# A change to a kernel

A Trainium2 kernel in Tile for eight cores. Each change is traced through the code before it is run; then its result is given, and at the end why.

## The inputs

From the reference program:

~~~python
kernel_name = 'mk_flamingo_gated_d1_seqx_r4_825e32'
~~~

The reference program's inputs, by name, type and shape, before any split over the cores:

~~~text
x: bfloat16 [4, 512, 512]
ctx_1024: bfloat16 [4, 512, 256]
g_xattn: bfloat16 [1]
g_ffn: bfloat16 [1]
L0_xattn_Wq: bfloat16 [128, 256]
L0_xattn_bq: bfloat16 [128]
L0_xattn_Wk: bfloat16 [128, 256]
L0_xattn_bk: bfloat16 [128]
L0_ffn_W_up: bfloat16 [2048, 512]
L0_ffn_W_gate: bfloat16 [2048, 512]
L0_ffn_W_down: bfloat16 [512, 2048]
~~~

## The kernel

This version passes the check below.

~~~python
import concourse.bass as bass
import concourse.tile as tile
from concourse import mybir
from concourse.libnrt import PhysicalAddress, get_dma_mask_from_physical, logical_to_physical_core_id
F32 = mybir.dt.float32
BF16 = mybir.dt.bfloat16
U16 = mybir.dt.uint16
ALU = mybir.AluOpType
ACT = mybir.ActivationFunctionType
AX = mybir.AxisListType
ET = mybir.EngineType
G8 = [list(range(8))]
NW = 2048 * 512
def input_shard_spec():
    b = ("core_a", "core_b")
    e = ("core_a", "core_b", "hbm")
    return {
        "x": (b, "hbm", None),
        "ctx_1024": (b, None, None),
        "L0_ffn_W_up": (e, None),
        "L0_ffn_W_gate": (e, None),
        "L0_ffn_W_down": (None, e),
    }
def kernel(tc, ins, outs):
    with (
        tc.sbuf_pool(name="sb", bufs=1) as sb,
        tc.psum_pool(name="ps", bufs=1) as pp,
        tc.manual_schedule(engines={ET.PE, ET.Activation, ET.DVE, ET.Pool, ET.SP}),
    ):
        _body(tc, ins, outs, sb, pp)
def _body(tc, ins, outs, sb, pp):
    nc = tc.nc
    V, S, PE = nc.vector, nc.scalar, nc.tensor
    out = outs[0][:, :, :].flatten_outer_dims()
    x_in = ins["x"][:, :, :].flatten_outer_dims()
    ctx_in = ins["ctx_1024"][:, :, :].flatten_outer_dims()
    def T(shape, dt, name):
        return sb.tile(shape, dt, name=name)
    def PB(k, shape, dt=F32):
        return pp.tile(shape, dt, name=f"bank{k}", tag=f"bank{k}")
    wraw = T([128, 3, 1024], BF16, "wraw")
    xs = T([128, 2, 512], BF16, "xs")
    cs = T([128, 4, 256], BF16, "cs")
    wqk = T([128, 2, 256], BF16, "wqk")
    bqk = T([128, 2], BF16, "bqk")
    gg = T([128, 2], BF16, "gg")
    nc.sync.dma_start(out=cs[:], in_=ctx_in.rearrange("(t p) c -> p t c", p=128))
    nc.sync.dma_start(out=wqk[:, 0], in_=ins["L0_xattn_Wq"][:, :])
    nc.sync.dma_start(out=wqk[:, 1], in_=ins["L0_xattn_Wk"][:, :])
    nc.sync.dma_start(out=wraw[:, 0].rearrange("p (j d) -> p j d", j=2), in_=ins["L0_ffn_W_up"][:, :].rearrange("(j p) d -> p j d", p=128))
    nc.sync.dma_start(out=wraw[:, 1].rearrange("p (j d) -> p j d", j=2), in_=ins["L0_ffn_W_gate"][:, :].rearrange("(j p) d -> p j d", p=128))
    nc.sync.dma_start(out=xs[:], in_=x_in.rearrange("(t p) d -> p t d", p=128))
    nc.sync.dma_start(out=wraw[:, 2].rearrange("p (t e) -> p t e", t=4), in_=ins["L0_ffn_W_down"][:, :].rearrange("(t p) e -> p t e", p=128))
    S.preload_act_table_set("natural_log_exp_and_others")
    S.dma_start(out=bqk[:, 0:1], in_=ins["L0_xattn_bq"][:].unsqueeze(1))
    S.dma_start(out=bqk[:, 1:2], in_=ins["L0_xattn_bk"][:].unsqueeze(1))
    S.dma_start(out=gg[:, 0:1], in_=ins["g_xattn"][:].unsqueeze(0).to_broadcast([128, 1]))
    S.dma_start(out=gg[:, 1:2], in_=ins["g_ffn"][:].unsqueeze(0).to_broadcast([128, 1]))
    stat_all = T([128, 8, 2], F32, "stat_all")
    stat_d = T([128, 8, 2], F32, "stat_d")
    w_all = [[T([128, 8, 4, 128], BF16, f"w_all{m}{j}") for j in range(2)] for m in range(2)]
    wd_all = [T([128, 8, 512], BF16, f"wd_all{j}") for j in range(2)]
    o_all = [T([128, 8, 256], BF16, f"o_all{k}") for k in range(4)]
    zw = T([128, 128], BF16, "zw")
    nc.vector.memset(zw[:], 0.0)
    with tc.collective(
        replica_groups=G8,
        shared_outs=[stat_all[:], stat_d[:]] + [w_all[m][j][:] for m in range(2) for j in range(2)] + [t[:] for t in wd_all] + [t[:] for t in o_all],
        sems=12,
    ) as cc:
        def bcast(k, dst, src, pat="R p f -> S p R f"):
            n = cc.remote_dma_broadcast_einops(dst, src, remote_sem=cc.sems[k], repeat=pat)
            cc.wait_inc(cc.sems[k], n, acquire=[dst])
        ident = T([128, 128], BF16, "ident")
        V.memset(ident[:], 1.0)
        nc.gpsimd.affine_select(out=ident[:], in_=ident[:], compare_op=ALU.is_equal, fill=0.0, base=0, pattern=[[-1, 128]], channel_multiplier=1)
        onesb = T([128, 128], BF16, "onesb")
        V.memset(onesb[:], 1.0)
        invd = T([128, 128], BF16, "invd")
        V.memset(invd[:], 1.0 / 512)
        ones = T([128, 128], F32, "ones")
        V.memset(ones[:], 1.0)
        pst = T([128, 4], F32, "pst")
        V.memset(pst[:], 0.0)
        c192 = T([128, 1], F32, "c192")
        V.memset(c192[:], 192.0)
        eps = T([128, 1], F32, "eps")
        V.memset(eps[:], 1e-5)
        misc = PB(7, [128, 512])
        wmp = PB(1, [128, 128])
        def warm(n):
            for _ in range(n):
                PE.matmul(wmp[:], zw[:], zw[:], start=True, stop=True)
        warm(23)
        cT = T([128, 2, 512], BF16, "cT")
        pc = [PB(3, [128, 512], BF16), PB(4, [128, 512], BF16)]
        for c in range(2):
            for t in range(4):
                PE.transpose(pc[c][:, t * 128:(t + 1) * 128], cs[:, t, c * 128:(c + 1) * 128], ident[:])
        wqkT = T([128, 2, 2, 128], BF16, "wqkT")
        pw = PB(2, [128, 2, 2, 128], BF16)
        for m in range(2):
            for c in range(2):
                PE.transpose(pw[:, m, c], wqk[:, m, c * 128:(c + 1) * 128], ident[:])
        S.copy(cT[:, 0], pc[0][:])
        bqf = T([128, 2], F32, "bqf")
        V.tensor_copy(bqf[:], bqk[:])
        V.tensor_copy(cT[:, 1], pc[1][:])
        V.tensor_copy(wqkT[:], pw[:])
        tg = T([128, 2], F32, "tg")
        warm(7)
        qkT = T([128, 2, 512], BF16, "qkT")
        pq = [PB(5 + m, [128, 512]) for m in range(2)]
        for m in range(2):
            for c in range(2):
                PE.matmul(pq[m][:], wqkT[:, m, c], cT[:, c], start=(c == 0), stop=(c == 1))
        wabs = T([128, 3, 1024], U16, "wabs")
        wTp = [None] * 3
        def w_abs(m):
            V.tensor_scalar(out=wabs[:, m], in0=wraw[:, m].bitcast(U16), scalar1=0x7FFF, scalar2=None, op0=ALU.bitwise_and)
        def w_transpose(m, bank):
            wTp[m] = PB(bank, [128, 1024], BF16)
            for j in range(2):
                for t in range(4):
                    if m < 2:
                        src = wraw[:, m].rearrange("p (j d) -> p j d", j=2)[:, j, t * 128:(t + 1) * 128]
                    else:
                        src = wraw[:, 2].rearrange("p (t e) -> p t e", t=4)[:, t, j * 128:(j + 1) * 128]
                    PE.transpose(wTp[m][:, (j * 4 + t) * 128:(j * 4 + t + 1) * 128], src, ident[:])
        def w_sum(m):
            for k in range(8):
                PE.matmul(misc[:, m:m + 1], wabs[:, m, k * 128:(k + 1) * 128].bitcast(BF16), onesb[:, 0:1], start=(k == 0), stop=(k == 7))
        w_abs(0)
        w_abs(1)
        w_transpose(0, 0)
        w_sum(0)
        w_sum(1)
        S.activation(out=qkT[:, 0], in_=pq[0][:], func=ACT.Identity, bias=bqf[:, 0:1])
        S.activation(out=tg[:], in_=gg[:], func=ACT.Exp, scale=2.0)
        V.tensor_scalar(out=qkT[:, 1], in0=pq[1][:], scalar1=bqf[:, 1:2], scalar2=None, op0=ALU.add)
        V.tensor_copy(pst[:, 0:2], misc[:, 0:2])
        bcast(0, stat_all[:], pst[:, 0:2])
        V.tensor_scalar(out=tg[:], in0=tg[:], scalar1=1.0, scalar2=None, op0=ALU.add)
        V.reciprocal(tg[:], tg[:])
        V.tensor_scalar(out=tg[:], in0=tg[:], scalar1=-2.0, scalar2=1.0, op0=ALU.mult, op1=ALU.add)
        xsq = T([128, 512], BF16, "xsq")
        ssq = T([128, 2], F32, "ssq")
        for t in range(2):
            S.activation(out=xsq[:], in_=xs[:, t], func=ACT.Square, accum_out=ssq[:, t:t + 1])
        warm(6)
        P = T([128, 4, 512], BF16, "P")
        PT = T([128, 4, 512], BF16, "PT")
        nmx = T([128, 4], F32, "nmx")
        Z = T([128, 4], F32, "Z")
        dc = T([128, 4], F32, "dc")
        dcb = T([128, 4], BF16, "dcb")
        D = T([128, 4, 128], BF16, "D")
        pe = [None] * 4
        def energy(i):
            pe[i] = PB(3 + i, [128, 512])
            PE.matmul(pe[i][:], qkT[:, 0, i * 128:(i + 1) * 128], qkT[:, 1], start=True, stop=True)
        def rowmax(i):
            V.tensor_reduce(out=nmx[:, i:i + 1], in_=pe[i][:], axis=AX.X, op=ALU.max, negate=True)
        def expo(i):
            S.activation(out=P[:, i], in_=pe[i][:], func=ACT.Exp, bias=nmx[:, i:i + 1], accum_out=Z[:, i:i + 1])
        def recip(i):
            V.reciprocal(dc[:, i:i + 1], Z[:, i:i + 1])
        def diag(i):
            V.tensor_scalar(out=D[:, i], in0=ident[:], scalar1=dc[:, i:i + 1], scalar2=tg[:, 0:1], op0=ALU.mult, op1=ALU.mult)
            nc.gpsimd.tensor_scalar(out=dcb[:, i:i + 1], in0=dc[:, i:i + 1], scalar1=tg[:, 0:1], scalar2=1.0 / 512, op0=ALU.mult, op1=ALU.mult)
        def ptrans(i):
            pt = PB(3 + i, [128, 4, 128])
            for j in range(4):
                PE.matmul(pt[:, j], P[:, i, j * 128:(j + 1) * 128], D[:, i], start=True, stop=True)
            return pt
        def pcol(i):
            for j in range(4):
                PE.matmul(misc[:, 64 + j * 4 + i:65 + j * 4 + i], P[:, i, j * 128:(j + 1) * 128], dcb[:, i:i + 1], start=True, stop=True)
        def pevac(i, pt, eng):
            if eng is V:
                V.tensor_copy(PT[:, :, i * 128:(i + 1) * 128], pt[:])
            else:
                S.copy(PT[:, :, i * 128:(i + 1) * 128], pt[:])
        scl = T([128, 4], F32, "scl")
        inv = T([128, 4], F32, "inv")
        qa = [T([128, 512], BF16, f"qa{k}") for k in range(6)]
        qw = [T([128, 512], BF16, f"qw{k}") for k in range(6)]
        def q_round(m, j, eng):
            k = m * 2 + j
            src = wTp[m][:, j * 512:(j + 1) * 512]
            if eng is V:
                V.tensor_scalar(out=qa[k][:], in0=src, scalar1=inv[:, m:m + 1], scalar2=192.0, op0=ALU.mult, op1=ALU.add)
            else:
                S.activation(out=qa[k][:], in_=src, func=ACT.Identity, scale=inv[:, m:m + 1], bias=c192[:])
        def q_clip(m, j):
            k = m * 2 + j
            V.tensor_scalar(out=qa[k][:], in0=qa[k][:], scalar1=193.0, scalar2=191.0, op0=ALU.min, op1=ALU.max)
        def q_send(m, j):
            k = m * 2 + j
            V.tensor_scalar(out=qw[k][:], in0=qa[k][:], scalar1=192.0, scalar2=None, op0=ALU.subtract)
            dst = wd_all[j][:] if m == 2 else w_all[m][j][:].rearrange("p r t e -> p r (t e)")
            bcast(2 + k, dst, qw[k][:])
        for i in range(4):
            energy(i)
        rowmax(0)
        rowmax(1)
        expo(0)
        expo(1)
        PE.matmul(misc[:, 8:24], ones[:], stat_all[:].rearrange("p r f -> p (r f)"), start=True, stop=True)
        pxt = PB(2, [128, 4, 256], BF16)
        for t in range(2):
            for j in range(4):
                PE.transpose(pxt[:, j, t * 128:(t + 1) * 128], xs[:, t, j * 128:(j + 1) * 128], ident[:])
        rowmax(2)
        V.tensor_reduce(out=scl[:, 0:2], in_=misc[:, 8:24].rearrange("p (r f) -> p f r", r=8), axis=AX.X, op=ALU.add)
        expo(2)
        rowmax(3)
        V.tensor_scalar(out=scl[:, 0:2], in0=scl[:, 0:2], scalar1=1.0 / NW, scalar2=1e-8, op0=ALU.mult, op1=ALU.add)
        recip(0)
        V.reciprocal(inv[:, 0:2], scl[:, 0:2])
        expo(3)
        recip(1)
        q_round(0, 0, V)
        diag(0)
        q_clip(0, 0)
        diag(1)
        q_send(0, 0)
        recip(2)
        warm(16)
        pt0 = ptrans(0)
        pcol(0)
        pt1 = ptrans(1)
        pcol(1)
        xT = T([128, 4, 256], BF16, "xT")
        S.copy(xT[:], pxt[:])
        pevac(0, pt0, S)
        diag(2)
        recip(3)
        pt2 = ptrans(2)
        pcol(2)
        pevac(2, pt2, S)
        pevac(1, pt1, V)
        diag(3)
        pt3 = ptrans(3)
        pcol(3)
        mx = T([128, 2], F32, "mx")
        mxb = T([128, 2], BF16, "mxb")
        var = T([128, 2], F32, "var")
        lv = T([128, 2], F32, "lv")
        sd = T([128, 2], F32, "sd")
        R1 = T([128, 2], F32, "R1")
        e2 = T([128, 2], F32, "e2")
        ml = T([128, 2], F32, "ml")
        Ds = T([128, 2, 128], BF16, "Ds")
        De = T([128, 2, 128], BF16, "De")
        for t in range(2):
            for j in range(4):
                PE.matmul(misc[:, 128 + t:129 + t], xT[:, j, t * 128:(t + 1) * 128], invd[:, 0:1], start=(j == 0), stop=(j == 3))
        V.tensor_copy(mx[:], misc[:, 128:130])
        abb = T([128, 4], BF16, "abb")
        with nc.allow_low_precision("bf16 like the probabilities themselves"):
            V.tensor_reduce(out=abb[:], in_=misc[:, 64:80].rearrange("p (j i) -> p j i", i=4), axis=AX.X, op=ALU.add)
        V.tensor_tensor(out=var[:], in0=mx[:], in1=mx[:], op=ALU.mult)
        V.tensor_copy(mxb[:], mx[:])
        V.scalar_tensor_tensor(out=var[:], in0=ssq[:], scalar=1.0 / 512, in1=var[:], op0=ALU.mult, op1=ALU.subtract)
        pevac(3, pt3, V)
        S.activation(out=lv[:], in_=var[:], func=ACT.Ln, bias=eps[:])
        S.activation(out=sd[:], in_=lv[:], func=ACT.Exp, scale=0.5)
        for t in range(2):
            S.activation(out=Ds[:, t], in_=ident[:], func=ACT.Copy, scale=sd[:, t:t + 1])
        S.activation(out=R1[:], in_=lv[:], func=ACT.Exp, scale=-0.5)
        x2T = [None] * 4
        def xmix(i):
            x2T[i] = PB(3 + i, [128, 256])
            for j in range(4):
                PE.matmul(x2T[i][:], PT[:, j, i * 128:(i + 1) * 128], xT[:, j], start=(j == 0), stop=False)
        def xadd(i):
            for t in range(2):
                PE.matmul(x2T[i][:, t * 128:(t + 1) * 128], xs[:, t, i * 128:(i + 1) * 128], Ds[:, t], start=False, stop=(t == 1))
        xmix(0)
        pM = PB(2, [128, 256])
        for j in range(4):
            PE.matmul(pM[:], abb[:, j:j + 1].to_broadcast([128, 128]), xT[:, j], start=(j == 0), stop=False)
        xmix(1)
        xmix(2)
        for t in range(2):
            PE.matmul(pM[:, t * 128:(t + 1) * 128], mxb[:, t:t + 1].to_broadcast([128, 128]), Ds[:, t], start=False, stop=(t == 1))
        for i in range(3):
            xadd(i)
        w_transpose(1, 1)
        xmix(3)
        xadd(3)
        mean = T([128, 256], F32, "mean")
        S.copy(mean[:], pM[:])
        hT = T([128, 4, 256], BF16, "hT")
        sq = T([128, 4, 256], BF16, "sq")
        q_round(1, 0, V)
        V.tensor_scalar(out=e2[:], in0=var[:], scalar1=1e-5, scalar2=1e-5, op0=ALU.add, op1=ALU.mult)
        q_clip(1, 0)
        w_abs(2)
        q_send(1, 0)
        q_round(0, 1, V)
        w_transpose(2, 0)
        w_sum(2)
        for i in range(4):
            V.tensor_tensor(out=hT[:, i], in0=x2T[i][:], in1=mean[:], op=ALU.subtract)
            S.activation(out=sq[:, i], in_=hT[:, i], func=ACT.Square)
        for t in range(2):
            V.tensor_scalar(out=De[:, t], in0=ident[:], scalar1=e2[:, t:t + 1], scalar2=None, op0=ALU.mult)
        V.tensor_copy(pst[:, 2:3], misc[:, 2:3])
        bcast(1, stat_d[:], pst[:, 2:4])
        q_clip(0, 1)
        q_round(1, 1, V)
        q_send(0, 1)
        q_clip(1, 1)
        V.tensor_scalar(out=ml[:], in0=mx[:], scalar1=tg[:, 0:1], scalar2=None, op0=ALU.mult)
        q_send(1, 1)
        def proj(m, j, r2, bank):
            b = PB(bank, [128, 2, 256])
            for u in range(2):
                for t in range(4):
                    PE.matmul(b[:, u], w_all[m][j][:, r2 * 2 + u, t], hT[:, t], start=(t == 0), stop=(t == 3))
            return b
        ups = [proj(0, 0, 0, 3)]
        pv = PB(7, [128, 512])
        for j in range(4):
            PE.matmul(pv[:, 0:256], invd[:], sq[:, j], start=(j == 0), stop=False)
        for t in range(2):
            PE.matmul(pv[:, t * 128:(t + 1) * 128], onesb[:], De[:, t], start=False, stop=(t == 1))
        for t in range(2):
            for j in range(4):
                PE.matmul(pv[:, 256 + t:257 + t], sq[:, j, t * 128:(t + 1) * 128], invd[:, 0:1], start=(j == 0), stop=False)
            PE.matmul(pv[:, 256 + t:257 + t], De[:, t], onesb[:, 0:1], start=False, stop=True)
            for j in range(4):
                PE.matmul(pv[:, 258 + t:259 + t], xT[:, j, t * 128:(t + 1) * 128], abb[:, j:j + 1], start=(j == 0), stop=(j == 3))
        Rx = T([128, 258], F32, "Rx")
        R = Rx[:, 0:256]
        Rl = Rx[:, 256:258]
        S.activation(out=Rx[:], in_=pv[:, 0:258], func=ACT.Ln)
        S.activation(out=Rx[:], in_=Rx[:], func=ACT.Exp, scale=-0.5)
        S.preload_act_table_set("silu_and_others")
        V.tensor_tensor(out=ml[:], in0=pv[:, 258:260], in1=ml[:], op=ALU.subtract)
        V.tensor_tensor(out=ml[:], in0=ml[:], in1=R1[:], op=ALU.mult)
        V.tensor_tensor(out=ml[:], in0=ml[:], in1=mx[:], op=ALU.add)
        hid = T([128, 2, 8, 256], BF16, "hid")
        def flat(a):
            return a.rearrange("p a b -> p (a b)")
        def upscale(pu):
            su = sb.tile([128, 2, 256], F32, name="su", tag="su", bufs=3)
            V.tensor_tensor(out=su[:], in0=pu[:], in1=R.unsqueeze(1).to_broadcast([128, 2, 256]), op=ALU.mult)
            sl = sb.tile([128, 512], F32, name="sl", tag="sl", bufs=4)
            S.activation(out=sl[:], in_=flat(su[:]), func=ACT.Silu, scale=scl[:, 0:1])
            return sl
        def gated(j, r2, sl, pg):
            V.tensor_tensor(out=flat(hid[:, j, r2 * 2:r2 * 2 + 2]), in0=sl[:], in1=flat(pg[:]), op=ALU.mult)
        ups.append(proj(0, 0, 1, 4))
        ups.append(proj(0, 0, 2, 5))
        ups.append(proj(0, 0, 3, 6))
        sls = [upscale(u) for u in ups[:3]]
        gs = [proj(1, 0, 0, 1)]
        gated(0, 0, sls[0], gs[0])
        sls.append(upscale(ups[3]))
        gs.append(proj(1, 0, 1, 2))
        gated(0, 1, sls[1], gs[1])
        gs.append(proj(1, 0, 2, 3))
        gated(0, 2, sls[2], gs[2])
        PE.matmul(pv[:, 272:288], ones[:], stat_d[:].rearrange("p r f -> p (r f)"), start=True, stop=True)
        V.tensor_reduce(out=scl[:, 2:3], in_=pv[:, 272:288].rearrange("p (r f) -> p f r", r=8)[:, 0:1], axis=AX.X, op=ALU.add)
        V.tensor_scalar(out=scl[:, 2:3], in0=scl[:, 2:3], scalar1=1.0 / NW, scalar2=1e-8, op0=ALU.mult, op1=ALU.add)
        V.reciprocal(inv[:, 2:3], scl[:, 2:3])
        for j in range(2):
            q_round(2, j, V)
            q_clip(2, j)
            q_send(2, j)
        gs.append(proj(1, 0, 3, 4))
        gated(0, 3, sls[3], gs[3])
        cf = T([128, 2], F32, "cf")
        V.tensor_scalar(out=cf[:], in0=Rl, scalar1=scl[:, 1:2], scalar2=scl[:, 2:3], op0=ALU.mult, op1=ALU.mult)
        V.tensor_scalar(out=cf[:], in0=cf[:], scalar1=tg[:, 1:2], scalar2=None, op0=ALU.mult)
        pu = proj(0, 1, 0, 5)
        sl = upscale(pu)
        pg = proj(1, 1, 0, 6)
        gated(1, 0, sl, pg)
        x2 = T([128, 2, 512], F32, "x2")
        ph = PB(1, [128, 2, 512], BF16)
        for t in range(2):
            for i in range(4):
                PE.transpose(ph[:, t, i * 128:(i + 1) * 128], hT[:, i, t * 128:(t + 1) * 128], ident[:])
        for t in range(2):
            S.activation(out=x2[:, t], in_=ph[:, t], func=ACT.Identity, scale=R1[:, t:t + 1], bias=ml[:, t:t + 1])
        order = [2, 3, 4, 5, 6, 0]
        for r2 in range(1, 4):
            pu = proj(0, 1, r2, order[2 * r2 - 2])
            sl = upscale(pu)
            pg = proj(1, 1, r2, order[2 * r2 - 1])
            gated(1, r2, sl, pg)
        om = T([128, 2, 512], BF16, "om")
        for t in range(2):
            for c in range(2):
                po = PB([1, 2, 3, 4][t * 2 + c], [128, 256])
                cc_ = slice(c * 256, (c + 1) * 256)
                for j in range(2):
                    for r in range(8):
                        PE.matmul(po[:], hid[:, j, r, t * 128:(t + 1) * 128], wd_all[j][:, r, cc_], start=(j == 0 and r == 0), stop=(j == 1 and r == 7))
                V.scalar_tensor_tensor(out=om[:, t, cc_], in0=po[:], scalar=cf[:, t:t + 1], in1=x2[:, t, cc_], op0=ALU.mult, op1=ALU.add)
        outv = out.rearrange("(r t p) d -> t p r d", r=8, t=2)
        for arm in tc.SwitchCoreId([ET.Pool, ET.SP], n=256):
            rank = arm.logical % 8
            phys = [logical_to_physical_core_id(arm.logical - rank + r, arm.node_id_4, trn_type="TRN2") for r in range(8)]
            dst = PhysicalAddress.from_phys(phys[0])
            mask = [get_dma_mask_from_physical(p, phys[0]) for p in phys]
            total = sum(bin(m).count("1") for m in mask[1:])
            for t in range(2):
                for c in range(2):
                    cc_ = slice(c * 256, (c + 1) * 256)
                    k = t * 2 + c
                    if rank:
                        cc.remote_dma(
                            o_all[k][:, rank],
                            om[:, t, cc_],
                            remote_sem=cc.sems[8 + k],
                            pid=dst.pnc,
                            routing_id=dst.rid,
                            dma_engine_mask=mask[rank],
                        )
                    else:
                        nc.sync.dma_start(out=outv[t][:, 0, cc_], in_=om[:, t, cc_])
                        cc.wait_inc(cc.sems[8 + k], total, acquire=[o_all[k][:]])
                        nc.sync.dma_start(out=outv[t][:, 1:8, cc_], in_=o_all[k][:, 1:8])
~~~

## The check

Each version is built for the chip and then run in the instruction-level simulator with its race detector on. The run must end, and the outputs must be finite and agree with the reference within bounds. A version can fail by a data race, a semaphore race, a deadlock, NaN or inf, wrong values, a read of memory that it has not written, or a refusal by the build. The simulator fills memory that was never written with NaN and refuses most reads of bytes that still belong to an earlier tile. Tile gives a tile its slot at its first write; tiles of one tag take their slots in the order in which the code first writes them, while other ready work may be reordered; a deadlock over slots is found when the kernel is built.

## Change 1, to the kernel above

~~~diff
--- before.py
+++ after.py
@@ -45,17 +45,17 @@
     bqk = T([128, 2], BF16, "bqk")
     gg = T([128, 2], BF16, "gg")
     nc.sync.dma_start(out=cs[:], in_=ctx_in.rearrange("(t p) c -> p t c", p=128))
+    nc.sync.dma_start(out=wqk[:, 1], in_=ins["L0_xattn_Wk"][:, :])
     nc.sync.dma_start(out=wqk[:, 0], in_=ins["L0_xattn_Wq"][:, :])
-    nc.sync.dma_start(out=wqk[:, 1], in_=ins["L0_xattn_Wk"][:, :])
     nc.sync.dma_start(out=wraw[:, 0].rearrange("p (j d) -> p j d", j=2), in_=ins["L0_ffn_W_up"][:, :].rearrange("(j p) d -> p j d", p=128))
+    nc.sync.dma_start(out=bqk[:, 0:1], in_=ins["L0_xattn_bq"][:].unsqueeze(1))
+    nc.sync.dma_start(out=bqk[:, 1:2], in_=ins["L0_xattn_bk"][:].unsqueeze(1))
+    nc.sync.dma_start(out=xs[:], in_=x_in.rearrange("(t p) d -> p t d", p=128))
     nc.sync.dma_start(out=wraw[:, 1].rearrange("p (j d) -> p j d", j=2), in_=ins["L0_ffn_W_gate"][:, :].rearrange("(j p) d -> p j d", p=128))
-    nc.sync.dma_start(out=xs[:], in_=x_in.rearrange("(t p) d -> p t d", p=128))
+    nc.sync.dma_start(out=gg[:, 0:1], in_=ins["g_xattn"][:].unsqueeze(0).to_broadcast([128, 1]))
+    nc.sync.dma_start(out=gg[:, 1:2], in_=ins["g_ffn"][:].unsqueeze(0).to_broadcast([128, 1]))
     nc.sync.dma_start(out=wraw[:, 2].rearrange("p (t e) -> p t e", t=4), in_=ins["L0_ffn_W_down"][:, :].rearrange("(t p) e -> p t e", p=128))
     S.preload_act_table_set("natural_log_exp_and_others")
-    S.dma_start(out=bqk[:, 0:1], in_=ins["L0_xattn_bq"][:].unsqueeze(1))
-    S.dma_start(out=bqk[:, 1:2], in_=ins["L0_xattn_bk"][:].unsqueeze(1))
-    S.dma_start(out=gg[:, 0:1], in_=ins["g_xattn"][:].unsqueeze(0).to_broadcast([128, 1]))
-    S.dma_start(out=gg[:, 1:2], in_=ins["g_ffn"][:].unsqueeze(0).to_broadcast([128, 1]))
     stat_all = T([128, 8, 2], F32, "stat_all")
     stat_d = T([128, 8, 2], F32, "stat_d")
     w_all = [[T([128, 8, 4, 128], BF16, f"w_all{m}{j}") for j in range(2)] for m in range(2)]
@@ -86,7 +86,6 @@
         V.memset(c192[:], 192.0)
         eps = T([128, 1], F32, "eps")
         V.memset(eps[:], 1e-5)
-        misc = PB(7, [128, 512])
         wmp = PB(1, [128, 128])
         def warm(n):
             for _ in range(n):
@@ -98,22 +97,25 @@
             for t in range(4):
                 PE.transpose(pc[c][:, t * 128:(t + 1) * 128], cs[:, t, c * 128:(c + 1) * 128], ident[:])
         wqkT = T([128, 2, 2, 128], BF16, "wqkT")
-        pw = PB(2, [128, 2, 2, 128], BF16)
-        for m in range(2):
+        pw = [PB(2, [128, 2, 128], BF16), PB(7, [128, 2, 128], BF16)]
+        for m in (1, 0):
             for c in range(2):
-                PE.transpose(pw[:, m, c], wqk[:, m, c * 128:(c + 1) * 128], ident[:])
+                PE.transpose(pw[m][:, c], wqk[:, m, c * 128:(c + 1) * 128], ident[:])
         S.copy(cT[:, 0], pc[0][:])
+        V.tensor_copy(cT[:, 1], pc[1][:])
+        S.copy(wqkT[:, 1], pw[1][:])
+        V.tensor_copy(wqkT[:, 0], pw[0][:])
         bqf = T([128, 2], F32, "bqf")
         V.tensor_copy(bqf[:], bqk[:])
-        V.tensor_copy(cT[:, 1], pc[1][:])
-        V.tensor_copy(wqkT[:], pw[:])
         tg = T([128, 2], F32, "tg")
-        warm(7)
+        warm(6)
+        B = [5, 6, 3, 4]
         qkT = T([128, 2, 512], BF16, "qkT")
-        pq = [PB(5 + m, [128, 512]) for m in range(2)]
-        for m in range(2):
-            for c in range(2):
-                PE.matmul(pq[m][:], wqkT[:, m, c], cT[:, c], start=(c == 0), stop=(c == 1))
+        pq = [[PB(B[2 - 2 * m + n], [128, 256]) for n in range(2)] for m in range(2)]
+        for m in (1, 0):
+            for n in range(2):
+                for c in range(2):
+                    PE.matmul(pq[m][n][:], wqkT[:, m, c], cT[:, c, n * 256:(n + 1) * 256], start=(c == 0), stop=(c == 1))
         wabs = T([128, 3, 1024], U16, "wabs")
         wTp = [None] * 3
         def w_abs(m):
@@ -131,23 +133,17 @@
             for k in range(8):
                 PE.matmul(misc[:, m:m + 1], wabs[:, m, k * 128:(k + 1) * 128].bitcast(BF16), onesb[:, 0:1], start=(k == 0), stop=(k == 7))
         w_abs(0)
-        w_abs(1)
         w_transpose(0, 0)
+        for m in (1, 0):
+            S.activation(out=qkT[:, m, 0:256], in_=pq[m][0][:], func=ACT.Identity, bias=bqf[:, m:m + 1])
+            V.tensor_scalar(out=qkT[:, m, 256:512], in0=pq[m][1][:], scalar1=bqf[:, m:m + 1], scalar2=None, op0=ALU.add)
+        misc = PB(7, [128, 512])
         w_sum(0)
-        w_sum(1)
-        S.activation(out=qkT[:, 0], in_=pq[0][:], func=ACT.Identity, bias=bqf[:, 0:1])
-        S.activation(out=tg[:], in_=gg[:], func=ACT.Exp, scale=2.0)
-        V.tensor_scalar(out=qkT[:, 1], in0=pq[1][:], scalar1=bqf[:, 1:2], scalar2=None, op0=ALU.add)
-        V.tensor_copy(pst[:, 0:2], misc[:, 0:2])
-        bcast(0, stat_all[:], pst[:, 0:2])
-        V.tensor_scalar(out=tg[:], in0=tg[:], scalar1=1.0, scalar2=None, op0=ALU.add)
-        V.reciprocal(tg[:], tg[:])
-        V.tensor_scalar(out=tg[:], in0=tg[:], scalar1=-2.0, scalar2=1.0, op0=ALU.mult, op1=ALU.add)
         xsq = T([128, 512], BF16, "xsq")
         ssq = T([128, 2], F32, "ssq")
-        for t in range(2):
-            S.activation(out=xsq[:], in_=xs[:, t], func=ACT.Square, accum_out=ssq[:, t:t + 1])
-        warm(6)
+        S.activation(out=xsq[:], in_=xs[:, 0], func=ACT.Square, accum_out=ssq[:, 0:1])
+        w_abs(1)
+        warm(4)
         P = T([128, 4, 512], BF16, "P")
         PT = T([128, 4, 512], BF16, "PT")
         nmx = T([128, 4], F32, "nmx")
@@ -157,7 +153,7 @@
         D = T([128, 4, 128], BF16, "D")
         pe = [None] * 4
         def energy(i):
-            pe[i] = PB(3 + i, [128, 512])
+            pe[i] = PB(B[i], [128, 512])
             PE.matmul(pe[i][:], qkT[:, 0, i * 128:(i + 1) * 128], qkT[:, 1], start=True, stop=True)
         def rowmax(i):
             V.tensor_reduce(out=nmx[:, i:i + 1], in_=pe[i][:], axis=AX.X, op=ALU.max, negate=True)
@@ -169,7 +165,7 @@
             V.tensor_scalar(out=D[:, i], in0=ident[:], scalar1=dc[:, i:i + 1], scalar2=tg[:, 0:1], op0=ALU.mult, op1=ALU.mult)
             nc.gpsimd.tensor_scalar(out=dcb[:, i:i + 1], in0=dc[:, i:i + 1], scalar1=tg[:, 0:1], scalar2=1.0 / 512, op0=ALU.mult, op1=ALU.mult)
         def ptrans(i):
-            pt = PB(3 + i, [128, 4, 128])
+            pt = PB(B[i], [128, 4, 128])
             for j in range(4):
                 PE.matmul(pt[:, j], P[:, i, j * 128:(j + 1) * 128], D[:, i], start=True, stop=True)
             return pt
@@ -202,47 +198,44 @@
             bcast(2 + k, dst, qw[k][:])
         for i in range(4):
             energy(i)
+        w_sum(1)
+        S.activation(out=tg[:], in_=gg[:], func=ACT.Exp, scale=2.0)
+        S.activation(out=xsq[:], in_=xs[:, 1], func=ACT.Square, accum_out=ssq[:, 1:2])
         rowmax(0)
+        V.tensor_copy(pst[:, 0:2], misc[:, 0:2])
+        bcast(0, stat_all[:], pst[:, 0:2])
+        expo(0)
+        pxt = PB(2, [128, 4, 256], BF16)
+        for t in range(2):
+            for j in range(4):
+                PE.transpose(pxt[:, j, t * 128:(t + 1) * 128], xs[:, t, j * 128:(j + 1) * 128], ident[:])
+        w_transpose(1, 1)
+        PE.matmul(misc[:, 8:24], ones[:], stat_all[:].rearrange("p r f -> p (r f)"), start=True, stop=True)
         rowmax(1)
-        expo(0)
+        V.tensor_scalar(out=tg[:], in0=tg[:], scalar1=1.0, scalar2=None, op0=ALU.add)
         expo(1)
-        PE.matmul(misc[:, 8:24], ones[:], stat_all[:].rearrange("p r f -> p (r f)"), start=True, stop=True)
-        pxt = PB(2, [128, 4, 256], BF16)
-        for t in range(2):
-            for j in range(4):
-                PE.transpose(pxt[:, j, t * 128:(t + 1) * 128], xs[:, t, j * 128:(j + 1) * 128], ident[:])
         rowmax(2)
+        V.reciprocal(tg[:], tg[:])
+        recip(0)
+        expo(2)
+        V.tensor_scalar(out=tg[:], in0=tg[:], scalar1=-2.0, scalar2=1.0, op0=ALU.mult, op1=ALU.add)
+        rowmax(3)
         V.tensor_reduce(out=scl[:, 0:2], in_=misc[:, 8:24].rearrange("p (r f) -> p f r", r=8), axis=AX.X, op=ALU.add)
-        expo(2)
-        rowmax(3)
+        diag(0)
+        pt0 = ptrans(0)
         V.tensor_scalar(out=scl[:, 0:2], in0=scl[:, 0:2], scalar1=1.0 / NW, scalar2=1e-8, op0=ALU.mult, op1=ALU.add)
-        recip(0)
+        recip(1)
         V.reciprocal(inv[:, 0:2], scl[:, 0:2])
         expo(3)
-        recip(1)
+        xT = T([128, 4, 256], BF16, "xT")
+        diag(1)
+        V.tensor_copy(xT[:], pxt[:])
+        pt1 = ptrans(1)
         q_round(0, 0, V)
-        diag(0)
-        q_clip(0, 0)
-        diag(1)
-        q_send(0, 0)
         recip(2)
-        warm(16)
-        pt0 = ptrans(0)
-        pcol(0)
-        pt1 = ptrans(1)
-        pcol(1)
-        xT = T([128, 4, 256], BF16, "xT")
-        S.copy(xT[:], pxt[:])
-        pevac(0, pt0, S)
-        diag(2)
-        recip(3)
-        pt2 = ptrans(2)
-        pcol(2)
-        pevac(2, pt2, S)
-        pevac(1, pt1, V)
-        diag(3)
-        pt3 = ptrans(3)
-        pcol(3)
+        for t in range(2):
+            for j in range(4):
+                PE.matmul(misc[:, 128 + t:129 + t], xT[:, j, t * 128:(t + 1) * 128], invd[:, 0:1], start=(j == 0), stop=(j == 3))
         mx = T([128, 2], F32, "mx")
         mxb = T([128, 2], BF16, "mxb")
         var = T([128, 2], F32, "var")
@@ -253,67 +246,72 @@
         ml = T([128, 2], F32, "ml")
         Ds = T([128, 2, 128], BF16, "Ds")
         De = T([128, 2, 128], BF16, "De")
-        for t in range(2):
-            for j in range(4):
-                PE.matmul(misc[:, 128 + t:129 + t], xT[:, j, t * 128:(t + 1) * 128], invd[:, 0:1], start=(j == 0), stop=(j == 3))
+        q_clip(0, 0)
+        diag(2)
+        q_send(0, 0)
+        pt2 = ptrans(2)
         V.tensor_copy(mx[:], misc[:, 128:130])
+        recip(3)
+        V.tensor_tensor(out=var[:], in0=mx[:], in1=mx[:], op=ALU.mult)
+        diag(3)
+        V.scalar_tensor_tensor(out=var[:], in0=ssq[:], scalar=1.0 / 512, in1=var[:], op0=ALU.mult, op1=ALU.subtract)
+        V.tensor_copy(mxb[:], mx[:])
+        pevac(0, pt0, S)
+        S.activation(out=lv[:], in_=var[:], func=ACT.Ln, bias=eps[:])
+        S.activation(out=sd[:], in_=lv[:], func=ACT.Exp, scale=0.5)
+        pevac(1, pt1, S)
+        pevac(2, pt2, S)
+        x2T = [None] * 2
+        def xmix(i):
+            if i % 2 == 0:
+                x2T[i // 2] = PB(B[i // 2], [128, 2, 256])
+            o = x2T[i // 2][:, i % 2]
+            for j in range(4):
+                PE.matmul(o, PT[:, j, i * 128:(i + 1) * 128], xT[:, j], start=(j == 0), stop=False)
+            for t in range(2):
+                PE.matmul(o[:, t * 128:(t + 1) * 128], xs[:, t, i * 128:(i + 1) * 128], Ds[:, t], start=False, stop=(t == 1))
+        pt3 = ptrans(3)
+        pevac(3, pt3, S)
+        for t in range(2):
+            V.tensor_scalar(out=Ds[:, t], in0=ident[:], scalar1=sd[:, t:t + 1], scalar2=None, op0=ALU.mult)
+        q_round(1, 0, V)
         abb = T([128, 4], BF16, "abb")
         with nc.allow_low_precision("bf16 like the probabilities themselves"):
             V.tensor_reduce(out=abb[:], in_=misc[:, 64:80].rearrange("p (j i) -> p j i", i=4), axis=AX.X, op=ALU.add)
-        V.tensor_tensor(out=var[:], in0=mx[:], in1=mx[:], op=ALU.mult)
-        V.tensor_copy(mxb[:], mx[:])
-        V.scalar_tensor_tensor(out=var[:], in0=ssq[:], scalar=1.0 / 512, in1=var[:], op0=ALU.mult, op1=ALU.subtract)
-        pevac(3, pt3, V)
-        S.activation(out=lv[:], in_=var[:], func=ACT.Ln, bias=eps[:])
-        S.activation(out=sd[:], in_=lv[:], func=ACT.Exp, scale=0.5)
-        for t in range(2):
-            S.activation(out=Ds[:, t], in_=ident[:], func=ACT.Copy, scale=sd[:, t:t + 1])
-        S.activation(out=R1[:], in_=lv[:], func=ACT.Exp, scale=-0.5)
-        x2T = [None] * 4
-        def xmix(i):
-            x2T[i] = PB(3 + i, [128, 256])
-            for j in range(4):
-                PE.matmul(x2T[i][:], PT[:, j, i * 128:(i + 1) * 128], xT[:, j], start=(j == 0), stop=False)
-        def xadd(i):
-            for t in range(2):
-                PE.matmul(x2T[i][:, t * 128:(t + 1) * 128], xs[:, t, i * 128:(i + 1) * 128], Ds[:, t], start=False, stop=(t == 1))
+        q_clip(1, 0)
+        V.tensor_scalar(out=e2[:], in0=var[:], scalar1=1e-5, scalar2=1e-5, op0=ALU.add, op1=ALU.mult)
+        q_send(1, 0)
+        w_abs(2)
         xmix(0)
+        for i in range(4):
+            pcol(i)
+        xmix(1)
         pM = PB(2, [128, 256])
         for j in range(4):
             PE.matmul(pM[:], abb[:, j:j + 1].to_broadcast([128, 128]), xT[:, j], start=(j == 0), stop=False)
-        xmix(1)
-        xmix(2)
         for t in range(2):
             PE.matmul(pM[:, t * 128:(t + 1) * 128], mxb[:, t:t + 1].to_broadcast([128, 128]), Ds[:, t], start=False, stop=(t == 1))
-        for i in range(3):
-            xadd(i)
-        w_transpose(1, 1)
-        xmix(3)
-        xadd(3)
         mean = T([128, 256], F32, "mean")
         S.copy(mean[:], pM[:])
+        xmix(2)
+        xmix(3)
+        w_sum(2)
         hT = T([128, 4, 256], BF16, "hT")
         sq = T([128, 4, 256], BF16, "sq")
-        q_round(1, 0, V)
-        V.tensor_scalar(out=e2[:], in0=var[:], scalar1=1e-5, scalar2=1e-5, op0=ALU.add, op1=ALU.mult)
-        q_clip(1, 0)
-        w_abs(2)
-        q_send(1, 0)
-        q_round(0, 1, V)
-        w_transpose(2, 0)
-        w_sum(2)
+        for t in range(2):
+            V.tensor_scalar(out=De[:, t], in0=ident[:], scalar1=e2[:, t:t + 1], scalar2=None, op0=ALU.mult)
         for i in range(4):
-            V.tensor_tensor(out=hT[:, i], in0=x2T[i][:], in1=mean[:], op=ALU.subtract)
+            V.tensor_tensor(out=hT[:, i], in0=x2T[i // 2][:, i % 2], in1=mean[:], op=ALU.subtract)
             S.activation(out=sq[:, i], in_=hT[:, i], func=ACT.Square)
-        for t in range(2):
-            V.tensor_scalar(out=De[:, t], in0=ident[:], scalar1=e2[:, t:t + 1], scalar2=None, op0=ALU.mult)
+        S.activation(out=R1[:], in_=lv[:], func=ACT.Exp, scale=-0.5)
         V.tensor_copy(pst[:, 2:3], misc[:, 2:3])
         bcast(1, stat_d[:], pst[:, 2:4])
+        q_round(0, 1, V)
+        V.tensor_scalar(out=ml[:], in0=mx[:], scalar1=tg[:, 0:1], scalar2=None, op0=ALU.mult)
         q_clip(0, 1)
         q_round(1, 1, V)
         q_send(0, 1)
         q_clip(1, 1)
-        V.tensor_scalar(out=ml[:], in0=mx[:], scalar1=tg[:, 0:1], scalar2=None, op0=ALU.mult)
         q_send(1, 1)
         def proj(m, j, r2, bank):
             b = PB(bank, [128, 2, 256])
@@ -321,7 +319,11 @@
                 for t in range(4):
                     PE.matmul(b[:, u], w_all[m][j][:, r2 * 2 + u, t], hT[:, t], start=(t == 0), stop=(t == 3))
             return b
-        ups = [proj(0, 0, 0, 3)]
+        ups = [PB(B[2], [128, 2, 256]), PB(B[3], [128, 2, 256])]
+        for u in range(2):
+            for t in range(4):
+                for r2 in range(2):
+                    PE.matmul(ups[r2][:, u], w_all[0][0][:, r2 * 2 + u, t], hT[:, t], start=(t == 0), stop=(t == 3))
         pv = PB(7, [128, 512])
         for j in range(4):
             PE.matmul(pv[:, 0:256], invd[:], sq[:, j], start=(j == 0), stop=False)
@@ -353,16 +355,16 @@
             return sl
         def gated(j, r2, sl, pg):
             V.tensor_tensor(out=flat(hid[:, j, r2 * 2:r2 * 2 + 2]), in0=sl[:], in1=flat(pg[:]), op=ALU.mult)
-        ups.append(proj(0, 0, 1, 4))
-        ups.append(proj(0, 0, 2, 5))
-        ups.append(proj(0, 0, 3, 6))
+        ups.append(proj(0, 0, 2, B[0]))
+        ups.append(proj(0, 0, 3, B[1]))
+        w_transpose(2, 0)
         sls = [upscale(u) for u in ups[:3]]
         gs = [proj(1, 0, 0, 1)]
         gated(0, 0, sls[0], gs[0])
         sls.append(upscale(ups[3]))
         gs.append(proj(1, 0, 1, 2))
         gated(0, 1, sls[1], gs[1])
-        gs.append(proj(1, 0, 2, 3))
+        gs.append(proj(1, 0, 2, B[2]))
         gated(0, 2, sls[2], gs[2])
         PE.matmul(pv[:, 272:288], ones[:], stat_d[:].rearrange("p r f -> p (r f)"), start=True, stop=True)
         V.tensor_reduce(out=scl[:, 2:3], in_=pv[:, 272:288].rearrange("p (r f) -> p f r", r=8)[:, 0:1], axis=AX.X, op=ALU.add)
@@ -372,14 +374,14 @@
             q_round(2, j, V)
             q_clip(2, j)
             q_send(2, j)
-        gs.append(proj(1, 0, 3, 4))
+        gs.append(proj(1, 0, 3, B[3]))
         gated(0, 3, sls[3], gs[3])
         cf = T([128, 2], F32, "cf")
         V.tensor_scalar(out=cf[:], in0=Rl, scalar1=scl[:, 1:2], scalar2=scl[:, 2:3], op0=ALU.mult, op1=ALU.mult)
         V.tensor_scalar(out=cf[:], in0=cf[:], scalar1=tg[:, 1:2], scalar2=None, op0=ALU.mult)
-        pu = proj(0, 1, 0, 5)
+        pu = proj(0, 1, 0, B[0])
         sl = upscale(pu)
-        pg = proj(1, 1, 0, 6)
+        pg = proj(1, 1, 0, B[1])
         gated(1, 0, sl, pg)
         x2 = T([128, 2, 512], F32, "x2")
         ph = PB(1, [128, 2, 512], BF16)
~~~

### Trace

1. Hunks in order.
 - Loads: `bqk` and `gg` move from the scalar queue to sync, and `wqk[:, 1]` goes before `wqk[:, 0]`.
 - `misc = PB(7, ...)` moves later. `pw` splits into two tiles on banks 2 and 7, evacuated by S and V into `wqkT`.
 - `B = [5, 6, 3, 4]`; `pq` becomes four [128, 256] tiles on banks 5, 6, 3, 4; `qkT` is written in halves.
 - `w_sum(1)`, `w_abs(1)`, the `tg` chain and the `ssq` squares are spread out. `energy` and `ptrans` use `B[i]`.
 - Softmax section is reordered; the four `pcol(i)` calls leave their places after `ptrans(i)`; `xT` is copied by V; all `pevac` go to S; `w_transpose(1, 1)` is earlier.
 - `x2T` becomes two [128, 2, 256] tiles; `xadd` is folded into `xmix`; `Ds` is made by V; `pcol` is now called after `xmix(0)`.
 - `w_transpose(2, 0)` is later; the first two `ups` are interleaved on banks 3 and 4; later `proj` banks use `B`.

2. Loads. Every destination is the same tile and slice, with the same source. Is `bqk` written before `V.tensor_copy(bqf[:], bqk[:])`? Both `nc.sync.dma_start` lines to `bqk` precede it, and the consumer depends on the tile. Likewise `gg` precedes `S.activation(out=tg[:], in_=gg[:], ...)`. Closed.

3. Banks 2 and 7 at the front. `pw[0]` takes bank 2 and `pw[1]` bank 7, each 2*128 BF16 = 512 bytes per partition. The loop `for m in (1, 0)` transposes into both, and `S.copy(wqkT[:, 1], pw[1][:])` and `V.tensor_copy(wqkT[:, 0], pw[0][:])` read them. `misc` takes bank 7 at its first write, `w_sum(0)`, after those evacuations in the code. Can the handover wait for ever? The S copy needs only the two transposes of m = 1, which stand earlier on PE. No cycle.

4. `pq`. For m = 1, n = 0, 1: `B[2 - 2 + n]` = banks 5, 6; for m = 0: `B[2 + n]` = banks 3, 4. Banks 3 and 4 held `pc`, read by `S.copy(cT[:, 0], ...)` and `V.tensor_copy(cT[:, 1], ...)` before. The m = 1 product needs only `cT` and `wqkT[:, 1]`. The four writes to `qkT` cover m = 0, 1 and columns 0:256, 256:512, so `energy(i)` finds all 512 columns. `energy(0)` on bank 5 follows the S read of `pq[1][0]`; `energy(3)` on bank 4 follows the V read of `pq[0][1]`. Closed.

5. Statistics. `w_abs(1)` precedes `w_sum(1)`; `V.tensor_copy(pst[:, 0:2], misc[:, 0:2])` follows both sums; the broadcast follows that copy. The PE matmul into `misc[:, 8:24]` waits for `stat_all`, and nothing the broadcast needs stands behind it on PE. `ssq[:, 0:1]` and `ssq[:, 1:2]` are both written before `var` uses them. `tg` gets Exp, then add, reciprocal and the affine step before `diag(0)` reads it.

6. `misc` columns, one reader at a time.
 - `misc[:, 0:2]`: written by `w_sum(0)` and `w_sum(1)`, then read.
 - `misc[:, 8:24]`: the ones matmul, then `V.tensor_reduce(out=scl[:, 0:2], ...)`.
 - `misc[:, 128:130]`: written after `V.tensor_copy(xT[:], pxt[:])`, then read into `mx`.
 - `misc[:, 64:80]`: the only writer is `pcol`, columns `64 + j * 4 + i`. With i = 0 and j = 0, 1, 2, 3 these are 64, 68, 72, 76; with i = 3 they end at 79.

7. Is `pcol` called before `misc[:, 64:80]` is read? The diff removes `pcol(0)` to `pcol(3)` after the `ptrans` calls. The sole remaining calls are `for i in range(4): pcol(i)` after `xmix(0)`. The reader, `V.tensor_reduce(out=abb[:], in_=misc[:, 64:80]...`, stands after `q_round(1, 0, V)` and before `q_clip(1, 0)`, `q_send(1, 0)`, `w_abs(2)` and `xmix(0)`. So the read is traced first, and dependency tracking makes `pcol` wait for the read, not the read for `pcol`.

8. Could PE get ahead so that values arrive in time? The tracked order puts the PE write after the V read of the same bytes. Besides, `xmix(0)` precedes `pcol` on PE and needs `Ds`, made by V just before the reduce. No order makes the read a correct one.

9. What lies in those bytes? Columns 64:80 of F32 are bytes 256 to 320 of bank 7. `pw[1]` filled bytes 0 to 512 of that bank with the transposed `Wk`. No instruction of the `misc` tile writes bytes 256 to 320 before the reduce: `w_sum` covers bytes 0 to 8, the statistics 32 to 96, the means 512 to 520. The bytes therefore still belong to the earlier tile `pw[1]`, and a read through `misc` is the kind that the simulator refuses.

10. Could accumulation flags count as writing them? The Trainium skill's PSUM page says a first matmul clears the written-bits of the bank, not its data, so the `start` matmuls into `misc` write no value there. The finding stands.

11. Remaining places. `xmix(0)` and `xmix(1)` share bank 5: group 0 is complete before group 1 starts, and that start clears bits only, so its data stay. Bank 5 was `pt0`, evacuated by S; bank 6 was `pt1`, likewise. The interleaved `ups` open one group per bank, 3 and 4, after `pevac(2, ...)` and `pevac(3, ...)`.

12. `w_transpose(2, 0)` takes bank 0 after `q_round(0, 1, V)`, its last old reader, and stands before `q_round(2, j, V)`. `proj(1, 0, 0, 1)` on bank 1 follows `q_round(1, 1, V)`. `ups[3]` on bank 6 follows the `hT` reads of `x2T[1]`. No cycle is seen. `pcol` reads `dcb`, which GpSimd writes in `diag` from SBUF operands only, which is legal.

13. Weighing. The read of `misc[:, 64:80]` ahead of its only writer is certain on every schedule and comes before any output. Were it tolerated, `abb` would hold sums of `Wk` elements and wrong values would follow, but the refusal comes first. The forecast is a read of bytes that still hold another tile's data.

Verdict before the run: it reads memory that it has not written, or goes out of bounds (chance of passing: 3 in 100).

### Result

The version read memory that it had not written, or went out of bounds.

~~~text
concourse.bass_interp.WorkerFailure: Worker process crashed during simulation: 1 (exit code 1), 2 (exit code 1), 3 (exit code 1), 4 (exit code 1), 5 (exit code 1), 6 (exit code 1), 7 (exit code 1), 8 (exit code 1)
Worker 1 raised RuntimeError: Attempt to read data for psum tensor bank7_235 (id: 11) accessed memory that's potentially conflicting with
- bank7_189 (line 40, id: 5)
(The other workers' errors are in this exception's `raised`, and on stderr.)
~~~

## Trying a fix

Steps 7 and 9 found this: `bank7_235` is `misc`, `bank7_189` is `pw[1]`, and the `abb` reduce reads columns 64:80 before any `pcol` writes them. The reduce moves behind the `pcol` loop, which keeps the change's place for `pcol`.

~~~diff
--- before.py
+++ after.py
@@ -276,7 +276,4 @@
             V.tensor_scalar(out=Ds[:, t], in0=ident[:], scalar1=sd[:, t:t + 1], scalar2=None, op0=ALU.mult)
         q_round(1, 0, V)
-        abb = T([128, 4], BF16, "abb")
-        with nc.allow_low_precision("bf16 like the probabilities themselves"):
-            V.tensor_reduce(out=abb[:], in_=misc[:, 64:80].rearrange("p (j i) -> p j i", i=4), axis=AX.X, op=ALU.add)
         q_clip(1, 0)
         V.tensor_scalar(out=e2[:], in0=var[:], scalar1=1e-5, scalar2=1e-5, op0=ALU.add, op1=ALU.mult)
@@ -286,4 +283,7 @@
         for i in range(4):
             pcol(i)
+        abb = T([128, 4], BF16, "abb")
+        with nc.allow_low_precision("bf16 like the probabilities themselves"):
+            V.tensor_reduce(out=abb[:], in_=misc[:, 64:80].rearrange("p (j i) -> p j i", i=4), axis=AX.X, op=ALU.add)
         xmix(1)
         pM = PB(2, [128, 256])
~~~

The sixteen `pcol` columns now precede the reduce, and the first reader of `abb`, the `pM` product, follows it. On V the reduce waits for `xmix(0)` and `pcol`, whose inputs `Ds`, `PT` and `dcb` come from work placed earlier, so no cycle arises. Nothing on V ahead of it needs `abb`. The remaining risk is a second fault that the early crash hid in the reordered banks. Chance of passing: 88 in 100.

The patched version passed the check.

The patched version was not run on a chip. It cures the fault, since the read of `misc[:, 64:80]` now depends on its writer. The later place of `pcol` is kept. What it gives up is the early place of the reduce on V, which now stands behind `w_abs(2)` and waits for PE. The printed code shows no other `misc` reader ahead of its writer.

## Why change 1 failed

The deciding rule stands in the check's text: most reads of bytes that still belong to an earlier tile are refused, and this reduce was. A new tile on a used bank has its own data only where its instructions have written. Before the change every `pcol` call stood above the reduce, each after its `ptrans`, and this order protected the read.

A chip would be harmed too (not run): by the code's order `abb` would sum leftover `Wk` bytes, and the PSUM page of the Trainium skill says that `first_mm` clears bits, not data.

The trace in hindsight. Steps 7 and 9 decided it, and their recount of columns, bytes and banks agrees with the code. Step 13 is false in "sums of `Wk` elements": each `abb` value would sum four F32 words, each made of two adjacent BF16 elements. The patched version, which differs from the failing one only in the place of the reduce, settles for the simulator the doubts closed in steps 3, 4, 11 and 12 about bank handovers and shared groups. Step 13's wrong values were not run.

To carry over. When a change moves the writes or the reads of columns of a tile, find every reader of those columns and check that it still comes after the writes in the code. If an earlier tile held the same bytes, work out in bytes which part the new tile has actually written.
